# A change to a kernel

A Trainium2 kernel in raw Bass. Each change is traced through the code before it is run; then its result is given, and at the end why.

## The inputs

The reference program's inputs, by name, type and shape:

~~~text
L0_attn_a_x: float32 [8, 512, 128]
L0_attn_a_Wq: float32 [128, 128]
L0_attn_a_bq: float32 [128]
L0_attn_a_Wk: float32 [128, 128]
L0_attn_a_bk: float32 [128]
L0_attn_a_Wv: float32 [128, 128]
L0_attn_a_bv: float32 [128]
L0_attn_a_Wo: float32 [128, 128]
L0_attn_a_bo: float32 [128]
L0_attn_a_decay_param: float32 []
L0_attn_b_Wq: float32 [128, 128]
L0_attn_b_bq: float32 [128]
L0_attn_b_Wk: float32 [128, 128]
L0_attn_b_bk: float32 [128]
L0_attn_b_Wv: float32 [128, 128]
L0_attn_b_bv: float32 [128]
L0_attn_b_Wo: float32 [128, 128]
L0_attn_b_bo: float32 [128]
L0_attn_b_head_mask: float32 [16]
L0_ffn_centroids: float32 [8, 128]
L0_ffn_ln_g: float32 [8, 128]
L0_ffn_ln_b: float32 [8, 128]
L0_ffn_w1: float32 [8, 512, 128]
L0_ffn_b1: float32 [8, 512]
L0_ffn_w2: float32 [8, 128, 512]
L0_ffn_b2: float32 [8, 128]
~~~

## The kernel

This version passes the check below. Parts that the changes do not touch are left out, as marked.

~~~python
import concourse.bass as bass
from concourse import mybir
from contextlib import ExitStack
F32 = mybir.dt.float32
F32R = mybir.dt.float32r
I32 = mybir.dt.int32
ALU = mybir.AluOpType
ACT = mybir.ActivationFunctionType
AX = mybir.AxisListType
D = 128
B, S = 8, 512
C = S // 128
NT = B * C
E, F = 8, 512
FC = F // 128
TILES = NT + E - 1
H, HD = 16, 8
G = 4
SETS = H // G
# ... lines 20 to 24 left out
def wait(eng, sem, per, b):
    if isinstance(b, int) and b < 0:
        return
    eng.wait_ge(sem, per * (b + 1))
def at_least(eng, sem, value):
    if isinstance(value, int) and value <= 0:
        return
    eng.wait_ge(sem, value)
def apart(eng, sem, value, passed):
    if isinstance(value, int) and value <= 0:
        return
    eng.wait_ge(sem, value)
    eng.sem_inc(passed, 1)
class Round:
    def __init__(self, b, half, par):
        self.b, self.half, self.par = b, half, par
# ... lines 41 to 60 left out
def hybrid(nc, x_in, Wq_a, bq_a, Wk_a, bk_a, Wv_a, bv_a, Wo_a, bo_a, decay,
# ... lines 62 to 64 left out
    with ctx:
        def sb(name, shape, dt=F32, c=ctx):
            return c.enter_context(nc.sbuf_tensor(name, shape, dt))
        early = ExitStack()
        held = []
        def sem(name):
            if held is None:
                return ctx.enter_context(nc.semaphore(name))
            held.append(early.enter_context(nc.semaphore(name)))
            return held[-1]
        PS = ctx.enter_context(nc.psum_tensor("PS", [128, 8, 512], F32))
        bank = [PS[:, i, :] for i in range(8)]
        quad = [b_.rearrange("p (c d) -> p c d", c=C) for b_ in bank]
        sorted_x = nc.dram_tensor("sorted_x", [TILES * 128, D], F32, kind="Internal").ap()
        sorted_y = nc.dram_tensor("sorted_y", [TILES * 128, D], F32, kind="Internal").ap()
        dve_passed, pool_passed, sp_passed = (ctx.enter_context(nc.semaphore(n))
                                              for n in ("dve_passed", "pool_passed", "sp_passed"))
        X = sb("X", [128, NT, D])
        XH = sb("XH", [128, NT, D])
        AFF = sb("AFF", [128, NT, E])
# ... lines 85 to 92 stand in the diff
        ID = CON[:, 0:128]
        LOW = CON[:, 128:256]
# ... lines 95 to 102 left out
        ONES = sb("ONES", [128, 128])
# ... lines 104 to 107 left out
        WB = sb("WB", [128, 4, D])
        REP = sb("REP", [128, 4, D])
# ... lines 110 to 115 stand in the diff
            W1U = sb("W1U", [128, 2, F], c=c0)
            B1E = sb("B1E", [128, E, FC], c=c0)
            B1R = sb("B1R", [128, 2, FC, D], c=c0)
            B2R = sb("B2R", [128, E, D], c=c0)
            SM = sb("SMALL", [61, D], c=c0)
            HM = sb("HM", [1, H], c=c0)
            u_mask, u_maskv = sem("u_mask"), sem("u_maskv")
            WBN = sb("WBN", [128, 4, D], c=c0)
            DT = sb("DT", [128, 4], c=c0)
            u_con, u_small, u_w, u_rep, u_b2 = (sem("u_" + n) for n in ("con", "small", "w", "rep", "b2"))
            u_w1n = [sem(f"u_w1n{i}") for i in range(2)]
            u_w2n = [sem(f"u_w2n{i}") for i in range(2)]
            u_col, u_colv, u_wbt, u_wbv = sem("u_col"), sem("u_colv"), sem("u_wbt"), sem("u_wbv")
            u_w1t, u_w1u, u_w1g, u_w2t, u_w2v = (sem("u_" + n) for n in ("w1t", "w1u", "w1g", "w2t", "w2v"))
            u_b1, u_b1e, u_b1r, u_c2, u_c2v = (sem("u_" + n) for n in ("b1", "b1e", "b1r", "c2", "c2v"))
            u_dec, u_e, u_ones, u_zero, u_xz = (sem("u_" + n) for n in ("dec", "e", "ones", "zero", "xz"))
            ZERO = sb("ZERO", [128, D], c=c0)
            block = c0.enter_context(nc.Block())
            @block.sync
            def _(sp):
                sp.dma_start(CON[:, :], consts).then_inc(u_con, 16)
# ... lines 137 to 145 stand in the diff
                    wait(sp, u_w1t, 1, r.b - 2)
# ... lines 147 to 154 left out
                sp.dma_start(sorted_x.rearrange("(t p) d -> p t d", p=128),
                             ZERO[:, :][:, None, :].broadcast_to([128, TILES, D])).then_inc(u_xz, 16)
                sp.wait_ge(u_xz, 16)
            @block.scalar
            def _(act):
                for k, w in enumerate((Wq_a, Wk_a, Wv_a, Wo_a)):
                    act.dma_start(WA[:, k, :], w).then_inc(u_w, 16)
                for k, v in enumerate((bv_a, bo_a, bv_b, bo_b)):
                    act.dma_start(REP[:, k, :], v[None, :].broadcast_to([128, D])).then_inc(u_rep, 16)
                act.dma_start(B2R[:, :, :], b2[None, :, :].broadcast_to([128, E, D])).then_inc(u_b2, 16)
                act.dma_start(DT[:, 0:1], decay[None, :].broadcast_to([128, 1])).then_inc(u_rep, 16)
# ... lines 166 to 172 stand in the diff
                    act.wait_ge(u_w1t, r.b + 1)
                    wait(act, u_b1, 1, r.b - 2)
                    wait(act, u_w1g, 1, r.b - 2)
                    nc.scalar.copy(W1U[:, r.par, :], bank[r.par][:, :]).then_inc(u_w1u, 1)
                    act.wait_ge(u_w2t, r.b + 1)
                    nc.scalar.copy(W2T[:, ds(r.b, 1), :, :].rearrange("p e c d -> p (e c) d"),
                                   quad[2 + r.par]).then_inc(u_w2v, 1)
                rounds(act, 0, 2, 8, 7, take)
            @block.gpsimd
            def _(pool):
                nc.gpsimd.memset(ONES[:, :], 1.0).then_inc(u_ones, 1)
                pool.wait_ge(u_mask, 16)
                nc.gpsimd.tensor_copy(SM[0:1, :].rearrange("o (h d) -> o h d", h=H),
                                      HM[:, :, None].broadcast_to([1, H, HD])).then_inc(u_maskv, 1)
                nc.gpsimd.memset(ZERO[:, :], 0.0).then_inc(u_zero, 1)
            @block.vector
            def _(dve):
                dve.wait_ge(u_col, 1)
                nc.vector.tensor_copy(COL[:, :], bank[0][:, 0:61]).then_inc(u_colv, 1)
# ... lines 192 to 201 left out
                def fold(r):
# ... lines 203 to 213 left out
                    nc.vector.tensor_copy(B1R[:, r.par, :, :],
                                          b1e[:, :, None].broadcast_to([128, FC, D])).then_inc(u_b1r, 1)
# ... lines 216 to 224 left out
            def _(pe):
                pe.wait_ge(u_con, 16)
                pe.wait_ge(u_small, 128)
                pe.wait_ge(u_maskv, 1)
                nc.tensor.transpose(bank[0][:, 0:61], SM[:, :], ID[0:61, 0:61]).then_inc(u_col, 1)
# ... lines 230 to 234 left out
                pe.wait_ge(u_wbv, 2)
# ... lines 236 to 263 left out
        with ExitStack() as c1:
# ... lines 265 to 283 left out
            x_here = [sem(f"a_x_here{i}") for i in range(2)]
            (stats, aggr, veps, rstd, u_done, xbo, uT, uTv, q_mm, qv, qd, k_mm, ke, kr, kt, v_mm, vv,
             s_mm, sm, kT_mm, kp, U_mm, mem, r_mm, rtv, o_mm, x1, stats1, aggr1, chain1, rstd1, u1, base,
             u1T_mm, u1Tv, aff_mm, affv) = (sem("a_" + n) for n in (
                 "stats aggr veps rstd u xbo uT uTv q qv qd k ke kr kt v vv s sm kT kp U mem r rtv o x1 "
                 "stats1 aggr1 chain1 rstd1 u1 base u1T u1Tv aff affv").split())
            block = c1.enter_context(nc.Block())
            LO, HI, END = 3, 7, 9
            @block.sync
            def _(sp):
                def load(r):
                    wait(sp, x_here[r.par], 16, r.half - 1)
                    sp.dma_start(X[:, ds(C * r.b, C), :],
                                 x_in[ds(r.b, 1), :, :].rearrange("o (c p) d -> p (o c) d", p=128)
                                 ).then_inc(x_here[r.par], 16)
                rounds(sp, 0, 2, 8, 7, load)
            @block.vector
            def _(dve):
# ... lines 302 to 345 left out
                def step(t):
# ... lines 347 to 367 left out
                    if t.within(B):
# ... lines 369 to 374 left out
                        dve.wait_ge(v_mm, r.b + 1)
                        nc.vector.tensor_tensor(V[r.par][:, :, :], quad[3],
                                                BVA[:, None, :].broadcast_to([128, C, D]), ALU.add).then_inc(vv, 1)
# ... lines 378 to 390 left out
            def _(pool):
# ... lines 392 to 438 left out
            def _(act):
                def step(t):
                    if t.within(B):
                        r = t
                        act.wait_ge(uT, r.b + 1)
                        wait(act, v_mm, 1, r.b - 2)
                        nc.scalar.copy(UT[r.par][:, :], bank[0][:, :]).then_inc(uTv, 1)
                    if (t + -1).within(B):
# ... lines 447 to 449 left out
                        nc.scalar.mul(KP[r.par][:, :, :], quad[3], DEC[:, 128:129]).then_inc(kp, 1)
                    if t.within(B):
# ... lines 452 to 455 left out
                        nc.scalar.activation(QT[r.par][:, :], bank[1][:, :], ACT.Identity, bias=BQA).then_inc(qv, 1)
                        act.wait_ge(k_mm, r.b + 1)
                        wait(act, kt, 1, r.b - 2)
                        nc.scalar.activation(KE[r.par][:, :], bank[2][:, :], ACT.Exp, bias=BKA).then_inc(ke, 1)
                        nc.scalar.activation(KR[r.par][:, :], bank[2][:, :], ACT.Relu, bias=BKA).then_inc(kr, 1)
                    if (t + -1).within(B):
# ... lines 462 to 464 left out
                        nc.scalar.copy(RT[r.par][:, :], bank[5][:, :]).then_inc(rtv, 1)
                    if (t + -2).within(B):
# ... lines 467 to 469 left out
                        nc.scalar.copy(U1T[r.par][:, :], bank[0][:, :]).then_inc(u1Tv, 1)
                rounds(act, 0, LO, HI, END, step)
            @block.tensor
            def _(pe):
                def step(t):
# ... lines 475 to 519 left out
                    if f.within(B):
# ... lines 521 to 524 left out
                        i.then_inc(v_mm, 1)
# ... lines 526 to 553 left out
        if upto == 1:
            with ExitStack() as cd:
                dd = sem("dd")
                block = cd.enter_context(nc.Block())
                @block.sync
                def _(sp):
                    for k, t in enumerate((X[:, :, :], XH[:, :, :])):
                        sp.dma_start(dbg[k].rearrange("(t p) d -> p t d", p=128), t).then_inc(dd, 16)
                    sp.dma_start(dbg[2, :, 0:8].rearrange("(t p) d -> p t d", p=128), AFF[:, :, :]).then_inc(dd, 16)
                    sp.dma_start(dbg[2, 0:128, 8:72], W1T[:, 3, 0:64]).then_inc(dd, 16)
                    sp.dma_start(dbg[2, 128:256, 8:72], C2[:, 3, 0:64]).then_inc(dd, 16)
# ... lines 565 to 572 stand in the diff
                EQ = sb(f"EQ{tag}", [128, NT, E], c=c)
                KEY = sb(f"KEY{tag}", [128, NT, E], c=c)
# ... lines 575 to 588 left out
                amax, exd, onehot, counts, chain, pos = (sem(f"r{tag}_{n}") for n in
                                                         ("amax", "exd", "onehot", "counts", "chain", "pos"))
                idx_here, xs_here = sem(f"r{tag}_idx"), sem(f"r{tag}_xs")
                sent = [sem(f"r{tag}_sent{i}") for i in range(2)]
                block = c.enter_context(nc.Block())
                code = CODE[:, None, :].broadcast_to([128, NT, E])
                @block.vector
                def _(dve):
# ... lines 597 to 631 left out
                    link(nc.vector.tensor_tensor(CMP[:, :, :], ROW39[0:1, :, None].broadcast_to([1, TILES, E - 1]),
                                                 CUM[0:1, None, 0:E - 1].broadcast_to([1, TILES, E - 1]),
# ... lines 634 to 636 left out
                    dve.wait_ge(pos, 1)
                    def stage(r):
# ... lines 639 to 644 stand in the diff
                    nc.scalar.activation(EX[:, :], AM[:, :], ACT.Exp, scale=-1.0).then_inc(exd, 1)
                    def stage(r):
                        at_least(act, sent[r.par], 16 * C * r.half)
                        nc.scalar.copy(XS[r.par][:, :, :], XH[:, ds(C * r.b, C), :]).then_inc(xs_here, 1)
                    rounds(act, 0, 2, 8, 7, stage)
                @block.tensor
                def _(pe):
                    pe.wait_ge(onehot, 1)
                    oh = OH[:, :, :].rearrange("p e t -> p (e t)")
                    nc.tensor.matmul(bank[0][:, 0:E * NT], LOW, oh, start=True, stop=True)
                    nc.tensor.matmul(bank[1][:, 0:E * NT], ONES[:, :], oh, start=True, stop=True).then_inc(counts, 1)
                @block.gpsimd
                def _(pool):
                    def send(r):
                        pool.wait_ge(idx_here, r.b + 1)
                        apart(pool, xs_here, r.b + 1, pool_passed)
                        for c_ in range(C):
                            nc.gpsimd.indirect_dma_start(
                                sorted_x, bass.IndirectOffsetOnAxis(ap=IDX[r.par][:, c_:c_ + 1], axis=0),
                                XS[r.par][:, c_, :], None).then_inc(sent[r.par], 16)
                    rounds(pool, 0, 2, 8, 7, send)
# ... lines 666 to 672 stand in the diff
                XT = [sb(f"f{tag}_xt{i}", [128, 128], c=c) for i in range(NB)]
                HM = [sb(f"f{tag}_h{i}", [128, FC, 128], c=c) for i in range(NB)]
                Y = [sb(f"f{tag}_y{i}", [128, D], c=c) for i in range(NB)]
                x_in_ = [sem(f"f{tag}_xin{i}") for i in range(NB)]
                w_in = [sem(f"f{tag}_win{i}") for i in range(NB)]
                y_out = [sem(f"f{tag}_yout{i}") for i in range(NB)]
                xt_mm, xtv, h_mm, hv, y_mm, yv = (sem(f"f{tag}_" + n) for n in ("xt", "xtv", "h", "hv", "y", "yv"))
                XB, HB, YB = (0, 1, 0), (3, 4, 5), (2, 6, 7)
                block = c.enter_context(nc.Block())
# ... lines 682 to 696 left out
                def _(sp):
                    def load(t, use, k):
                        at_least(sp, xt_mm, t - 2)
                        sp.dma_start(XT_IN[k][:, :], sorted_x[ds(128 * t, 128), :]).then_inc(x_in_[k], 16)
                        e = expert(sp, t)
                        at_least(sp, h_mm, t - 2)
                        sp.dma_start(W1B[k][:, :], W1T[:, ds(e, 1), :].rearrange("p e f -> p (e f)")
                                     ).then_inc(w_in[k], 16)
                    tiles(sp, load, 0)
                @block.gpsimd
                def _(pool):
                    def store(t, use, k):
                        pool.wait_ge(yv, t + 1)
                        nc.gpsimd.dma_start(sorted_y[ds(128 * t, 128), :], Y[k][:, :]).then_inc(y_out[k], 16)
                    tiles(pool, store, 0)
                    for k in range(NB):
                        pool.wait_ge(y_out[k], 16 * TILES // NB)
                @block.scalar
                def _(act):
                    def step(t, use, k):
                        act.wait_ge(xt_mm, t + 1)
                        at_least(act, h_mm, t - 2)
                        nc.scalar.copy(XT[k][:, :], bank[XB[k]][:, 0:128]).then_inc(xtv, 1)
                    tiles(act, step, 0)
                @block.vector
                def _(dve):
                    def step(t, use, k):
                        z = back(t, use, k, 0)
                        if z:
                            e = expert(dve, z[0])
                            dve.wait_ge(h_mm, z[0] + 1)
                            at_least(dve, y_mm, z[0] - 2)
                            nc.vector.tensor_tensor(
                                HM[k][:, :, :], quad[HB[k]],
                                NB1[:, ds(e, 1), :].rearrange("p e c -> p (e c)")[:, :, None]
                                .broadcast_to([128, FC, 128]), ALU.max).then_inc(hv, 1)
                        z = back(t, use, k, 1)
                        if z:
                            e = expert(dve, z[0])
                            dve.wait_ge(y_mm, z[0] + 1)
                            at_least(dve, y_out[z[2]], 16 * z[1])
                            nc.vector.tensor_tensor(Y[z[2]][:, :], bank[YB[z[2]]][:, 0:D],
                                                    C2[:, ds(e, 1), :].rearrange("p e d -> p (e d)"),
                                                    ALU.add).then_inc(yv, 1)
                    tiles(dve, step, 1)
                @block.tensor
                def _(pe):
                    def step(t, use, k):
                        z = back(t, use, k, 0)
                        if z:
                            pe.wait_ge(x_in_[k], 16 * (use + 1))
                            at_least(pe, xtv, t - (0, 2, 1)[k])
                            nc.tensor.transpose(bank[XB[k]][:, 0:128], XT_IN[k][:, :], ID).then_inc(xt_mm, 1)
# ... lines 750 to 760 left out
                        if z:
# ... lines 762 to 765 left out
                            for f in range(FC):
                                m = nc.tensor.matmul(bank[YB[kk]][:, 0:D], HM[kk][:, f, :],
                                                     W2T[:, ds(e, 1), f, :].rearrange("p e d -> p (e d)"),
                                                     start=(f == 0), stop=(f == FC - 1))
                            m.then_inc(y_mm, 1)
                    tiles(pe, step, 2)
        def attention():
            with ExitStack() as c:
# ... lines 774 to 798 stand in the diff
                 u3T_mm, u3Tv, aff_mm, affv) = (sem("b_" + n) for n in (
                     "idx x2 xbo stats aggr veps rstd u2 u2T u2Tv q qf k kf q_parts k_parts "
                     "q_stack k_stack v vv mx_mm mx mh mhl ones_in s exps av o_v "
# ... lines 802 to 807 stand in the diff
                gath = [sem(f"b_gath{i}") for i in range(2)]
                O, MISC = bank[6], bank[7]
                MQ = quad[7]
                SLOTS = SETS * C
# ... lines 812 to 816 left out
                def misc_free(pe, t, k):
                    for back_ in range(1, 3 * SLOTS):
# ... lines 819 to 825 left out
                        at_least(pe, signal, per * r.b + s + 1)
                        return
                def m_slot(t, k):
                    return (t, 2 + k // C) if k < SLOTS // 2 else (t + 1, k // C - 2)
                FIRST, LO, HI, END = -2, 2, 6, 8
# ... lines 831 to 853 stand in the diff
                            r = t + ahead
                            if not r.within(B):
                                continue
                            if what == "q":
                                stack(r, QS, (QHI, QHI, QLO), q_parts, q_stack)
                            if what == "k":
                                stack(r, KS, (KHI, KLO, KHI), k_parts, k_stack)
# ... lines 861 to 876 stand in the diff
                                GA[r.par][:, c_, :], None, sorted_y,
                                bass.IndirectOffsetOnAxis(ap=IDX[r.par][:, c_:c_ + 1], axis=0)
                            ).then_inc(gath[r.par], 16)
                    def maxima(r, s):
                        pool.wait_ge(mx, SLOTS * G * r.b + C * G * (s + 1))
# ... lines 882 to 889 stand in the diff
                        wait(pool, u2, 1, r.b - 2)
# ... lines 891 to 894 left out
                    def rstd_out(r):
# ... lines 896 to 906 left out
                        op(tt[:, 6, :], tt[:, 5, :], EPS1, ALU.add)
# ... lines 908 to 914 stand in the diff
                        nc.gpsimd.tensor_tensor(lo[:, :], full[:, :], hi[:, :].bitcast(F32),
                                                ALU.subtract).then_inc(done, 1)
                    def step(t):
                        for k in range(SLOTS):
                            if k == 0 and (t + 2).within(B):
                                gather(t + 2)
                            if k == 2 and (t + -1).within(B):
                                r = t + -1
                                pool.wait_ge(otr_v, SETS * (r.b + 1))
                                wait(pool, att_mm, 1, r.b - 1)
                                nc.gpsimd.tensor_tensor(ATB[r.par][:, :, :], AT[r.par][:, :, :],
                                                        BVB[:, None, :].broadcast_to([128, C, D]),
                                                        ALU.add).then_inc(atb, 1)
# ... lines 928 to 941 left out
                            if k == 13 and (t + -1).within(B):
# ... lines 943 to 945 left out
                                nc.gpsimd.tensor_tensor(xb, xb, U3[r.par][:, :, :], ALU.add).then_inc(base, 1)
# ... lines 947 to 951 left out
                @block.vector
                def _(dve):
# ... lines 954 to 959 stand in the diff
                        dve.wait_ge(gath[r.par], 16 * C * (r.half + 1))
                        for c_ in range(C):
                            i = nc.vector.scalar_tensor_tensor(xs(r, c_), GA[r.par][:, c_, :],
                                                               ALPHA[:, ds(C * r.b + c_, 1)], xs(r, c_),
                                                               ALU.mult, ALU.add)
                        i.then_inc(x2, 1)
# ... lines 966 to 977 left out
                    def step(t):
                        for k in range(SLOTS):
# ... lines 980 to 982 left out
                            if r.within(B):
                                for g in range(G):
                                    n = SLOTS * G * r.b + C * G * s + G * (k % C) + g
                                    dve.wait_ge(mx_mm, n + 1)
# ... lines 987 to 990 left out
                            if what == "otr" and r.within(B):
                                n = SETS * r.b + s
                                rows = MQ.rearrange("p c (g a) -> p c g a", g=G)
                                dve.wait_ge(otr_mm, n + 1)
# ... lines 995 to 1001 stand in the diff
                                    ALU.mult).then_inc(otr_v, 1)
# ... lines 1003 to 1028 left out
                            if what == "aff" and r.within(B):
                                apart(dve, aff_mm, r.b + 1, dve_passed)
# ... lines 1031 to 1033 left out
                            if k == 4 and (t + 2).within(B):
                                add_ffn(t + 2)
# ... lines 1036 to 1042 stand in the diff
                                                                ALU.subtract, ALU.mult)
                                i.then_inc(u2, 1)
                    rounds(dve, FIRST, LO, HI, END, step)
                @block.scalar
                def _(act):
# ... lines 1048 to 1053 left out
                    def step(t):
                        for k in range(SLOTS):
                            if t.within(B):
                                r = t
                                for j in range(2):
                                    act.wait_ge(s_mm, 2 * SLOTS * r.b + 2 * k + j + 1)
                                    at_least(act, av, SLOTS * r.b + k - 1)
                                    nc.scalar.activation(P[k % 2][:, 2 * j:2 * j + 2, :], PS[:, 2 * j:2 * j + 2, :],
                                                         ACT.Exp, scale=SCALE).then_inc(exps, 1)
                            what, ahead, s = misc[k]
                            r = t + ahead
# ... lines 1065 to 1077 stand in the diff
                                    wait(act, q_parts, 1, r.b - 1)
                                    nc.scalar.activation(QF[:, :], MISC, ACT.Identity, bias=BQB).then_inc(qf, 1)
# ... lines 1080 to 1083 left out
                                if what == "v":
                                    act.wait_ge(v_mm, r.b + 1)
# ... lines 1086 to 1088 left out
                                if what == "att":
                                    act.wait_ge(att_mm, r.b + 1)
                                    wait(act, o_mm, 1, r.b - 1)
                                    nc.scalar.copy(ATT[r.par][:, :], MISC).then_inc(att_v, 1)
                                if what == "u3T":
                                    act.wait_ge(u3T_mm, r.b + 1)
                                    wait(act, aff_mm, 1, r.b - 1)
                                    nc.scalar.copy(U3T[r.par][:, :], MISC).then_inc(u3Tv, 1)
                            if k % C == 0:
                                r, s = (t, k // C - 1) if k else (t + -1, SETS - 1)
                                if r.within(B):
                                    n = SETS * r.b + s
                                    act.wait_ge(av, SLOTS * r.b + C * (s + 1))
                                    at_least(act, otr_mm, n - 1)
                                    nc.scalar.copy(OSB[s % 2][:, :], O).then_inc(o_v, 1)
                    rounds(act, FIRST, LO, HI, END, step)
                @block.tensor
                def _(pe):
                    pe.wait_ge(ones_in, 16 * 2 * G)
                    pe.wait_ge(vones, 1)
                    def products(r, k):
                        s, c_ = k // C, k % C
                        if c_ == 0:
                            at_least(pe, o_v, SETS * r.b + s)
                            if k == 0:
                                pe.wait_ge(vv, r.b + 1)
                        pe.wait_ge(exps, 2 * (SLOTS * r.b + k + 1))
# ... lines 1116 to 1119 left out
                    def step(t):
                        for k in range(SLOTS):
                            for j in range(2):
# ... lines 1123 to 1147 stand in the diff
                            if r.within(B):
                                misc_free(pe, t, k)
                                if what == "u2T":
# ... lines 1151 to 1153 left out
                                    i.then_inc(u2T_mm, 1)
# ... lines 1155 to 1160 left out
                                if what == "mt":
# ... lines 1162 to 1168 stand in the diff
                                    pe.wait_ge(u2Tv, r.b + 1)
                                    nc.tensor.matmul(MISC, WB[:, 0 if what == "q" else 1, :], U2T[r.par][:, :],
                                                     start=True, stop=True).then_inc(q_mm if what == "q" else k_mm, 1)
                                if what == "v":
# ... lines 1173 to 1175 left out
                                    i.then_inc(v_mm, 1)
                                if what == "att":
                                    pe.wait_ge(atb, r.b + 1)
# ... lines 1179 to 1203 left out
        def finish():
            with ExitStack() as c:
                IDX = [sb(f"z_IDX{i}", [128, C], I32, c=c) for i in range(2)]
                GA = [sb(f"z_GA{i}", [128, C, D], c=c) for i in range(2)]
                idx_here, done = sem("z_idx"), sem("z_done")
                gath = [sem(f"z_gath{i}") for i in range(2)]
                stored = sem("z_stored")
                block = c.enter_context(nc.Block())
                @block.gpsimd
                def _(pool):
                    def gather(r):
                        wait(pool, done, 1, r.b - 2)
                        apart(pool, idx_here, r.b + 1, pool_passed)
                        for c_ in range(C):
                            nc.gpsimd.indirect_dma_start(
                                GA[r.par][:, c_, :], None, sorted_y,
                                bass.IndirectOffsetOnAxis(ap=IDX[r.par][:, c_:c_ + 1], axis=0)
                            ).then_inc(gath[r.par], 16)
                    rounds(pool, 0, 2, 8, 7, gather)
                @block.vector
                def _(dve):
                    def index(r):
                        apart(dve, gath[r.par], 16 * C * r.half, dve_passed)
                        nc.vector.tensor_copy(IDX[r.par][:, :], POS[:, ds(C * r.b, C)]).then_inc(idx_here, 1)
                    def add(r):
                        if (r + 1).within(B):
                            index(r + 1)
                        dve.wait_ge(gath[r.par], 16 * C * (r.half + 1))
                        for c_ in range(C):
                            xs = X[:, ds(C * r.b + c_, 1), :].rearrange("p o d -> p (o d)")
                            i = nc.vector.scalar_tensor_tensor(xs, GA[r.par][:, c_, :],
                                                               ALPHA[:, ds(C * r.b + c_, 1)], xs,
                                                               ALU.mult, ALU.add)
                        i.then_inc(done, 1)
                    index(Round(0, 0, 0))
                    rounds(dve, 0, 1, 7, 7, add)
                @block.sync
                def _(sp):
                    def store(r):
                        sp.wait_ge(done, r.b + 1)
                        sp.dma_start(out[ds(r.b, 1), :, :].rearrange("o (c p) d -> p (o c) d", p=128),
                                     X[:, ds(C * r.b, C), :]).then_inc(stored, 16)
                    rounds(sp, 0, 2, 8, 7, store)
                    sp.wait_ge(stored, 16 * B)
        def dump(n, parts):
            with ExitStack() as cd:
                dd = sem("dd")
                cd.enter_context(nc.allow_non_contiguous_dma(reason="debug"))
                block = cd.enter_context(nc.Block())
                @block.sync
                def _(sp):
                    for o, i in parts:
                        sp.dma_start(o, i).then_inc(dd, 16)
                    sp.wait_ge(dd, 16 * len(parts))
        with nc.Block() as block:
            @block.gpsimd
            def _(pool):
                for s in held:
# ... lines 1262 to 1273 stand in the diff
        attention()
        if upto == 4:
# ... lines 1276 to 1283 stand in the diff
        'L0_attn_b_Wk', 'L0_attn_b_bk', 'L0_attn_b_Wv', 'L0_attn_b_bv', 'L0_attn_b_Wo', 'L0_attn_b_bo',
# ... lines 1285 to 1319 left out
~~~

## The check

Each version is built for the chip and then run in the instruction-level simulator with its race detector on. The run must end, and the outputs must be finite and agree with the reference within bounds. A version can fail by a data race, a semaphore race, a deadlock, NaN or inf, wrong values, a read of memory that it has not written, or a refusal by the build. The simulator fills memory that was never written with NaN and refuses most reads of bytes that still belong to an earlier tile.

## Change 1, to the kernel above

~~~diff
--- before.py
+++ after.py
@@ -85,8 +85,6 @@
         POS = sb("POS", [128, NT], I32)
         ALPHA = sb("ALPHA", [128, NT])
         TE = sb("TE", [1, TILES], I32)
-        W1T = sb("W1T", [128, E, F])
-        W2T = sb("W2T", [128, E, FC, D])
         NB1 = sb("NB1", [128, E, FC])
         C2 = sb("C2", [128, E, D])
         CON = sb("CON", [128, 1080])
@@ -110,6 +108,11 @@
         DEC = sb("DEC", [128, 129])
         DROW = sb("DROW", [128, 129])
         BVA, BOA, BVB, BOB = (REP[:, k, :] for k in range(4))
+        weights = ExitStack()
+        W1T = sb("W1T", [128, E, F], c=weights)
+        W2T = sb("W2T", [128, E, FC, D], c=weights)
+        w1_dram = nc.dram_tensor("w1_kept", [128, E * F], F32, kind="Internal").ap()
+        w2_dram = nc.dram_tensor("w2_kept", [128, E * F], F32, kind="Internal").ap()
         with ExitStack() as c0:
             W1N = sb("W1N", [128, 2, FC, D], c=c0)
             W2N = sb("W2N", [128, 2, F], c=c0)
@@ -137,9 +140,13 @@
                 sp.dma_start(HM[:, :], head_mask[None, :]).then_inc(u_mask, 16)
                 rows = [(ln_g, 1, 9), (ln_b, 9, 17), (b1.rearrange("e (c f) -> (e c) f", c=FC), 17, 49),
                         (cent, 49, 57), (bq_a[None, :], 57, 58), (bk_a[None, :], 58, 59),
-                        (bq_b[None, :], 59, 60), (bk_b[None, :], 60, 61)]
+                        ]
                 for src, a, z in rows:
                     sp.dma_start(SM[a:z, :], src).then_inc(u_small, 16)
+                with nc.allow_non_contiguous_dma(reason="256 numbers"):
+                    for src, a in ((bq_b, 59), (bk_b, 60)):
+                        sp.dma_start(SM[a:a + 1, :].rearrange("o (x s) -> o x s", s=SETS),
+                                     src[None, :].rearrange("o (s x) -> o x s", s=SETS)).then_inc(u_small, 16)
                 for k, w in enumerate((Wq_b, Wk_b, Wv_b, Wo_b)):
                     sp.dma_start(WBN[:, k, :], w).then_inc(u_w, 16)
                 def load(r):
@@ -166,7 +173,10 @@
                 act.wait_ge(u_rep, 80)
                 nc.scalar.activation(DT[:, 1:2], DT[:, 0:1], ACT.Exp, scale=-1.0).then_inc(u_e, 1)
                 act.wait_ge(u_wbt, 1)
-                nc.scalar.copy(WB[:, 0:3, :], quad[1][:, 0:3, :]).then_inc(u_wbv, 1)
+                for k in range(2):
+                    nc.scalar.copy(WB[:, k, :].rearrange("p (g d s) -> p g s d", g=G, s=SETS),
+                                   quad[1][:, k, :].rearrange("p (s g d) -> p g s d", g=G, s=SETS))
+                nc.scalar.copy(WB[:, 2, :], quad[1][:, 2, :]).then_inc(u_wbv, 1)
                 act.wait_ge(u_colv, 1)
                 nc.scalar.mul(WB[:, 3, :], quad[1][:, 3, :], MASKH).then_inc(u_wbv, 1)
                 def take(r):
@@ -565,8 +575,9 @@
                     sp.dma_start(dbg[2, 256:384, 8:40], NB1[:, :, :].rearrange("p e c -> p (e c)")).then_inc(dd, 16)
                     sp.wait_ge(dd, 96)
             return
-        def route(tag):
+        def route(tag, W1T, W2T):
             with ExitStack() as c:
+                w_kept = sem(f"r{tag}_w")
                 AM = sb(f"AM{tag}", [128, NT], c=c)
                 EX = sb(f"EX{tag}", [128, NT], c=c)
                 EX1 = sb(f"EX1{tag}", [128, NT], c=c)
@@ -639,6 +650,12 @@
                         apart(dve, sent[r.par], 16 * C * r.half, dve_passed)
                         nc.vector.tensor_copy(IDX[r.par][:, :], POS[:, ds(C * r.b, C)]).then_inc(idx_here, 1)
                     rounds(dve, 0, 2, 8, 7, stage)
+                @block.sync
+                def _(sp):
+                    for kept, w in ((w1_dram, W1T[:, :, :].rearrange("p e f -> p (e f)")),
+                                    (w2_dram, W2T[:, :, :, :].rearrange("p e c d -> p (e c d)"))):
+                        sp.dma_start(*((kept, w) if tag == 1 else (w, kept))).then_inc(w_kept, 16)
+                    sp.wait_ge(w_kept, 32)
                 @block.scalar
                 def _(act):
                     act.wait_ge(amax, 1)
@@ -666,7 +683,7 @@
                     for i in range(2):
                         pool.wait_ge(sent[i], 16 * C * B // 2)
         NB = 3
-        def experts(tag):
+        def experts(tag, W1T, W2T):
             with ExitStack() as c:
                 XT_IN = [sb(f"f{tag}_x{i}", [128, D], c=c) for i in range(NB)]
                 W1B = [sb(f"f{tag}_w{i}", [128, F], c=c) for i in range(NB)]
@@ -774,25 +791,27 @@
                 def two(name, shape, dt=F32):
                     return [sb(f"b_{name}{i}", shape, dt, c=c) for i in range(2)]
                 IDX = two("IDX", [128, C], I32)
-                GA = two("GA", [128, C, D])
+                GA = [sb("b_GA", [128, C, D], c=c)] * 2
                 st, mv, st3, mv3 = two("st", [128, C, 6]), two("mv", [128, C, 2]), two("st3", [128, C, 6]), \
                     two("mv3", [128, C, 2])
                 tmp = two("tmp", [128, 8, C])
-                U2, U2T = two("U2", [128, C, D]), two("U2T", [128, S])
+                U2, U2T = [sb("b_U2", [128, C, D], c=c)] * 2, [sb("b_U2T", [128, S], c=c)] * 2
                 QF, KF = sb("b_QF", [128, S], c=c), sb("b_KF", [128, S], c=c)
                 QHI, QLO = sb("b_QHI", [128, S], F32R, c=c), sb("b_QLO", [128, S], F32R, c=c)
                 KHI, KLO = sb("b_KHI", [128, S], F32R, c=c), sb("b_KLO", [128, S], F32R, c=c)
-                QS, KS = two("QS", [128, SETS, S], F32R), two("KS", [128, SETS, S], F32R)
+                QS, KS = two("QS", [128, SETS, S], F32R), two("KS", [128, SETS, G, S], F32R)
+                ZERO = sb("b_ZERO", [G, S], c=c)
                 VA = two("VA", [128, C, H, AUG])
                 NM = two("NM", [128, SETS, C, G])
                 MH = two("MH", [128, SETS, C, G], F32R)
-                MHL = two("MHL", [128, SETS, C, G, 2])
+                MHL = two("MHL", [128, SETS, C, 2, G])
                 MTS = [sb(f"b_MTS{i}", [2 * G, S], F32R, c=c) for i in range(2)]
                 P = two("P", [128, G, S])
                 OSB = two("OSB", [128, S])
                 RC = two("RC", [128, C, G])
-                AT, ATB, ATT = two("AT", [128, C, D]), two("ATB", [128, C, D]), two("ATT", [128, S])
-                U3, U3T = two("U3", [128, C, D]), two("U3T", [128, S])
+                AT, ATB = [sb("b_AT", [128, C, D], c=c)] * 2, [sb("b_ATB", [128, C, D], c=c)] * 2
+                ATT, U3 = [sb("b_ATT", [128, S], c=c)] * 2, [sb("b_U3", [128, C, D], c=c)] * 2
+                U3T = [sb("b_U3T", [128, S], c=c)] * 2
                 (idx_here, x2, xbo, stats, aggr, veps, rstd, u2, u2T_mm, u2Tv, q_mm, qf, k_mm, kf, q_parts, k_parts,
                  q_stack, k_stack, v_mm, vv, mx_mm, mx, mh, mhl, ones_in, s_mm, exps, av, o_v,
                  otr_mm, rc, otr_v, atb, att_mm, att_v, o_mm, x3, stats3, aggr3, chain3, rstd3, u3, base,
@@ -802,6 +821,7 @@
                      "otr rc otr_v atb att att_v o x3 stats3 aggr3 chain3 rstd3 u3 base "
                      "u3T u3Tv aff affv").split())
                 mt_mm = sem("b_mt_mm")
+                k_zero, q_clear = sem("b_k_zero"), sem("b_q_clear")
                 q_hi, k_hi, vones, va_zero = sem("b_q_hi"), sem("b_k_hi"), sem("b_vones"), sem("b_va_zero")
                 mt_v = sem("b_mt_v")
                 mrow = [sem(f"b_mrow{s}") for s in range(SETS)]
@@ -831,23 +851,28 @@
                 block = c.enter_context(nc.Block())
                 @block.sync
                 def _(sp):
+                    sp.wait_ge(k_zero, 1)
                     for p in range(2):
                         for g in range(G):
-                            sp.dma_start(KS[p][32 * g + 24:32 * g + 26, :, :].bitcast(F32)
-                                         .rearrange("r s (c k) -> r (s c) k", c=C),
-                                         ONES[0:2, None, :].broadcast_to([2, SETS * C, 128])
-                                         ).then_inc(ones_in, 16)
+                            for s in range(SETS):
+                                sp.dma_start(KS[p][32 * g + 24:32 * g + 26, s, g, :].bitcast(F32)
+                                             .rearrange("r (c k) -> r c k", c=C),
+                                             ONES[0:2, None, :].broadcast_to([2, C, 128])).then_inc(ones_in, 16)
                     def stack(r, dst, parts, src_ready, done):
                         apart(sp, src_ready, r.b + 1, sp_passed)
-                        apart(sp, done, 16 * 3 * G * SETS * r.b, sp_passed)
+                        apart(sp, done, 16 * 3 * G * r.b, sp_passed)
                         apart(sp, s_mm, 2 * SLOTS * (r.b - 1), sp_passed)
                         for n, part in enumerate(parts):
                             for g in range(G):
+                                z = slice(32 * g + 8 * n, 32 * g + 8 * n + 8)
+                                to = dst[r.par][z, :, :] if dst is QS else dst[r.par][z, :, g, :]
+                                sp.dma_start(to.bitcast(F32), part[32 * g:32 * g + 32, :].bitcast(F32)
+                                             ).then_inc(done, 16)
+                        if dst is QS:
+                            for m in range(2):
                                 for s in range(SETS):
-                                    a = 32 * s + 8 * g
-                                    z = 32 * g + 8 * n
-                                    sp.dma_start(dst[r.par][z:z + 8, s, :].bitcast(F32),
-                                                 part[a:a + 8, :].bitcast(F32)).then_inc(done, 16)
+                                    sp.dma_start(QS[r.par][24 + m:128:32, s, :].bitcast(F32), ZERO[:, :]
+                                                 ).then_inc(q_clear, 16)
                     def step(t):
                         for k in range(SLOTS):
                             what, ahead, s = misc[k]
@@ -861,16 +886,17 @@
                             if what == "mt":
                                 n = SETS * r.b + s
                                 apart(sp, mt_v, n + 1, sp_passed)
-                                apart(sp, mrow[s], 16 * G * r.b, sp_passed)
-                                for g in range(G):
-                                    sp.dma_start(QS[r.par][32 * g + 24:32 * g + 26, s, :].bitcast(F32),
-                                                 MTS[s % 2][2 * g:2 * g + 2, :].bitcast(F32)
+                                apart(sp, mrow[s], 32 * r.b, sp_passed)
+                                at_least(sp, mx_mm, SLOTS * G * r.b + C * G * (s + 1))
+                                for m in range(2):
+                                    sp.dma_start(QS[r.par][24 + m:128:32, s, :].bitcast(F32),
+                                                 MTS[s % 2][G * m:G * m + G, :].bitcast(F32)
                                                  ).then_inc(mrow[s], 16)
                     rounds(sp, FIRST, LO, HI, END, step)
                 @block.gpsimd
                 def _(pool):
                     def gather(r):
-                        wait(pool, x2, 1, r.b - 2)
+                        wait(pool, x2, 1, r.b - 1)
                         apart(pool, idx_here, r.b + 1, pool_passed)
                         for c_ in range(C):
                             nc.gpsimd.indirect_dma_start(
@@ -882,8 +908,8 @@
                         apart(pool, mt_mm, SETS * (r.b - 2) + s + 1, pool_passed)
                         nc.gpsimd.tensor_copy(MH[r.par][:, s, :, :], NM[r.par][:, s, :, :]).then_inc(mh, 1)
                         apart(pool, mh, SETS * r.b + s + 1, pool_passed)
-                        nc.gpsimd.tensor_copy(MHL[r.par][:, s, :, :, 0], MH[r.par][:, s, :, :].bitcast(F32))
-                        nc.gpsimd.tensor_tensor(MHL[r.par][:, s, :, :, 1], NM[r.par][:, s, :, :],
+                        nc.gpsimd.tensor_copy(MHL[r.par][:, s, :, 0, :], MH[r.par][:, s, :, :].bitcast(F32))
+                        nc.gpsimd.tensor_tensor(MHL[r.par][:, s, :, 1, :], NM[r.par][:, s, :, :],
                                                 MH[r.par][:, s, :, :].bitcast(F32), ALU.subtract).then_inc(mhl, 1)
                     def rstd_in(r):
                         pool.wait_ge(aggr, r.b + 1)
@@ -908,7 +934,7 @@
                         op(tt[:, 3, :], tt[:, 6, :], MHALF, ALU.pow)
                         nc.gpsimd.tensor_tensor(tt[:, 7, :], tt[:, 3, :], tt[:, 2, :], ALU.mult).then_inc(rstd3, 1)
                     def parts(r, full, hi, lo, ready, stacked, first, done):
-                        wait(pool, stacked, 16 * 3 * G * SETS, r.b - 1)
+                        wait(pool, stacked, 16 * 3 * G, r.b - 1)
                         apart(pool, ready, r.b + 1, pool_passed)
                         nc.gpsimd.tensor_copy(hi[:, :], full[:, :]).then_inc(first, 1)
                         pool.wait_ge(first, r.b + 1)
@@ -954,6 +980,10 @@
                     for p in range(2):
                         i = nc.vector.memset(VA[p][:, :, :, :], 0.0)
                     i.then_inc(va_zero, 1)
+                    for p in range(2):
+                        nc.vector.memset(KS[p][:, :, :, :].bitcast(F32), 0.0)
+                        nc.vector.memset(QS[p][:, :, :].bitcast(F32), 0.0)
+                    nc.vector.memset(ZERO[:, :], 0.0).then_inc(k_zero, 1)
                     def xs(r, c_):
                         return X[:, ds(C * r.b + c_, 1), :].rearrange("p o d -> p (o d)")
                     def add_ffn(r):
@@ -995,7 +1025,7 @@
                                 nc.vector.reciprocal(RC[s % 2][:, :, :], rows[:, :, :, HD]).then_inc(rc, 1)
                                 dve.wait_ge(rc, n + 1)
                                 if s == 0:
-                                    wait(dve, atb, 1, r.b - 2)
+                                    wait(dve, atb, 1, r.b - 1)
                                 nc.vector.tensor_tensor(
                                     AT[r.par][:, :, 32 * s:32 * s + 32].rearrange("p c (g d) -> p c g d", g=G),
                                     rows[:, :, :, 0:HD], RC[s % 2][:, :, :, None].broadcast_to([128, C, G, HD]),
@@ -1036,7 +1066,7 @@
                             if k == 8 and (t + 2).within(B):
                                 r = t + 2
                                 dve.wait_ge(rstd, r.b + 1)
-                                wait(dve, u2T_mm, 1, r.b - 2)
+                                wait(dve, u2T_mm, 1, r.b - 1)
                                 for c_ in range(C):
                                     i = nc.vector.tensor_scalar(U2[r.par][:, c_, :], xs(r, c_),
                                                                 mv[r.par][:, c_, 0:1], tmp[r.par][:, 0, c_:c_ + 1],
@@ -1065,13 +1095,13 @@
                             if r.within(B):
                                 if what == "u2T":
                                     act.wait_ge(u2T_mm, r.b + 1)
-                                    wait(act, v_mm, 1, r.b - 2)
+                                    wait(act, v_mm, 1, r.b - 1)
                                     nc.scalar.copy(U2T[r.par][:, :], MISC).then_inc(u2Tv, 1)
                                 if what == "mt":
                                     n = SETS * r.b + s
                                     act.wait_ge(mt_mm, n + 1)
                                     sb_, rb = (s - 2, r.b) if s >= 2 else (s + 2, r.b - 1)
-                                    at_least(act, mrow[sb_], 16 * G * (rb + 1))
+                                    at_least(act, mrow[sb_], 32 * (rb + 1))
                                     nc.scalar.copy(MTS[s % 2][:, :], MISC[0:2 * G, :]).then_inc(mt_v, 1)
                                 if what == "q":
                                     act.wait_ge(q_mm, r.b + 1)
@@ -1123,25 +1153,24 @@
                                 if t.within(B):
                                     r, s, c_ = t, k // C, k % C
                                     if c_ == 0 and j == 0:
-                                        pe.wait_ge(mrow[s], 16 * G * (r.b + 1))
+                                        pe.wait_ge(mrow[s], 32 * (r.b + 1))
                                     at_least(pe, exps, 2 * (SLOTS * r.b + k) + j - 1)
                                     for g in (2 * j, 2 * j + 1):
-                                        i = nc.tensor.matmul(bank[g], KS[r.par][32 * g:32 * g + 26, s,
-                                                                                128 * c_:128 * c_ + 128],
-                                                             QS[r.par][32 * g:32 * g + 26, s, :],
-                                                             start=True, stop=True)
+                                        i = nc.tensor.matmul(bank[g], KS[r.par][:, s, g, 128 * c_:128 * c_ + 128],
+                                                             QS[r.par][:, s, :], start=True, stop=True)
                                     i.then_inc(s_mm, 1)
                                 r, s = m_slot(t, k)
                                 if r.within(B):
                                     if k == SLOTS // 2 and j == 0:
-                                        pe.wait_ge(q_stack, 16 * 3 * G * SETS * (r.b + 1))
-                                        pe.wait_ge(k_stack, 16 * 3 * G * SETS * (r.b + 1))
+                                        pe.wait_ge(q_stack, 16 * 3 * G * (r.b + 1))
+                                        pe.wait_ge(k_stack, 16 * 3 * G * (r.b + 1))
+                                        pe.wait_ge(q_clear, 16 * 2 * SETS * (r.b + 1))
                                     for g in (2 * j, 2 * j + 1):
                                         n = SLOTS * G * r.b + C * G * s + G * (k % C) + g
                                         at_least(pe, mx, n - 1)
                                         qt = 128 * (k % C)
-                                        nc.tensor.matmul(bank[4 + g % 2], QS[r.par][32 * g:32 * g + 24, s, qt:qt + 128],
-                                                         KS[r.par][32 * g:32 * g + 24, s, :],
+                                        nc.tensor.matmul(bank[4 + g % 2], QS[r.par][:, s, qt:qt + 128],
+                                                         KS[r.par][:, s, g, :],
                                                          start=True, stop=True).then_inc(mx_mm, 1)
                             what, ahead, s = misc[k]
                             r = t + ahead
@@ -1162,7 +1191,7 @@
                                     pe.wait_ge(mhl, SETS * r.b + s + 1)
                                     for c_ in range(C):
                                         i = nc.tensor.transpose(MQ[0:2 * G, c_, :],
-                                                                MHL[r.par][:, s, c_, :, :].rearrange("p g r -> p (g r)"),
+                                                                MHL[r.par][:, s, c_, :, :].rearrange("p m g -> p (m g)"),
                                                                 ID)
                                     i.then_inc(mt_mm, 1)
                                 if what in ("q", "k"):
@@ -1262,12 +1291,13 @@
                     pool.sem_clear(s)
         held = None
         early.close()
-        route(1)
+        route(1, W1T, W2T)
         if upto == 2:
             return dump(2, [(dbg[0], sorted_x[0:4096, :]), (dbg[1, :, 0:1].rearrange("(t p) o -> p (t o)", p=128), ALPHA[:, :]),
                             (dbg[1, 0:1, 64:103], TE[:, :].bitcast(F32)),
                             (dbg[2, :, 0:1].rearrange("(t p) o -> p (t o)", p=128), POS[:, :].bitcast(F32))])
-        experts(1)
+        experts(1, W1T, W2T)
+        weights.close()
         if upto == 3:
             return dump(3, [(dbg[0], sorted_y[0:4096, :]), (dbg[1, 0:896], sorted_y[4096:, :]),
                             (dbg[2, :, 0:1].rearrange("(t p) o -> p (t o)", p=128), POS[:, :].bitcast(F32))])
@@ -1276,8 +1306,10 @@
             return dump(4, [(dbg[k].rearrange("(t p) d -> p t d", p=128), t) for k, t in
                             enumerate((X[:, :, :], XH[:, :, :]))] +
                         [(dbg[2, :, 0:8].rearrange("(t p) d -> p t d", p=128), AFF[:, :, :])])
-        route(2)
-        experts(2)
+        W1T = sb("W1T2", [128, E, F])
+        W2T = sb("W2T2", [128, E, FC, D])
+        route(2, W1T, W2T)
+        experts(2, W1T, W2T)
         finish()
 _INS = ['L0_attn_a_x', 'L0_attn_a_Wq', 'L0_attn_a_bq', 'L0_attn_a_Wk', 'L0_attn_a_bk', 'L0_attn_a_Wv',
         'L0_attn_a_bv', 'L0_attn_a_Wo', 'L0_attn_a_bo', 'L0_attn_a_decay_param', 'L0_attn_b_Wq', 'L0_attn_b_bq',
~~~

### Trace

1. Hunks in order.
 - W1T and W2T (16 KiB a partition each) move to an ExitStack `weights`. `w1_dram` and `w2_dram` are new.
 - The bq_b and bk_b rows of SM are loaded permuted. WB 0 and 1 are copied permuted on ScalarE.
 - `route` gains weight arguments, a semaphore `w_kept` and a SP block. `experts` gains the arguments.
 - In attention, GA, U2, U2T, AT, ATB, ATT, U3 and U3T become single buffers. KS gains a G dimension, ZERO is new, and MHL becomes (m, g).
 - `k_zero` and `q_clear` are new. The ones DMAs are split by set, the stacks merged, the mrow DMAs merged, and several waits go from b-2 to b-1.
 - Score and maximum matmuls take all 128 partitions.
 - `weights.close()` comes after experts(1). W1T2 and W2T2 are allocated after attention.

2. Does the setup count still match? `rows` has 6 entries and the new loop adds 2, so u_small reaches 8*16 = 128, which is what `pe.wait_ge(u_small, 128)` asks. SM[59, 4x+s] takes bq_b[32s+x]. With x = 8g+d the channel is 32g+4d+s, and the WB view "(g d s)" says the same. The copies have shape [128, 4, 4, 8] on both sides. Three ScalarE instructions precede the first u_wbv increment; ScalarE's queue is strict FIFO, so the increment on the third follows the other two. Bias and weight agree.

3. Are the kept weights present before they are read? In route(1) SP writes W1T and W2T to DRAM and waits for w_kept 32, two DMAs. In route(2), under a separate semaphore, it loads them into W1T2 and W2T2 and waits for 32 again before its part of the block ends. experts(2) receives those objects. The bytes have a writer under the right name.

4. Does space grow? KS goes from 2*8 to 2*32 KiB (+48), and ZERO adds 2. The weights free 32 and the eight halved buffers free 8*2 = 16. Net growth in attention is 2 KiB, and the total cannot be formed from the printed lines.

5. Do the stacks put the right values in the right rows? QF partition 32g+4d+s goes from `part[32 * g:32 * g + 32, :]`, [32, 512], to QS[32g+8n+d, s, :], [8, 4, 512]. Both sides hold 16384 elements in the order d, s, column. Per block there are 3*G = 12 DMAs, and the waits use `16 * 3 * G` in the stack, in `parts` and in PE. KS for head g is nonzero only on rows 32g..32g+25, since DVE zeroes all of KS first, so the other heads' Q rows are multiplied by zero. Products are right once every row has landed.

6. Does the 128-row maximum pick up rows 24 and 25? KS holds ones there, so QS must hold zeros. The clears are 2*SETS = 8 DMAs a block, 128 increments, and PE waits `16 * 2 * SETS * (r.b + 1)`. The mrow write to set s comes only after mx_mm reaches 64b+16(s+1), so after that set's maxima. Can clears of block b+1 fill the wait for block b? For a middle b, SP first waits for s_mm of 32b, which PE reaches after k = 15 of step b-1; PE passed block b's clear wait at k = 8 of that step. For block 1 the s_mm value is 0 and places no wait. There the order rests on q_parts, which needs q_mm of block 1; its place in `misc` is among left-out lines. No fault is shown here.

7. The mrow count: two DMAs give 32 a block and set. PE, ScalarE and SP all use 32. MTS row 4m+g goes to QS partition 32g+24+m, which is what the slice `24+m:128:32` selects in order of g, and MHL was reordered to (m, g) to match.

8. Single buffers: gather waits for x2 of b-1, U2 for u2T_mm of b-1, U2T for v_mm of b-1, AT for atb of b-1. ATT and U3T already waited for o_mm and aff_mm of b-1, ATB for att_mm of b-1. U3's write is in left-out lines, so that one stays undecided.

9. The ones. SP now runs p in 2, g in 4, s in 4, one DMA each with `.then_inc(ones_in, 16)`: 32 DMAs, 512 in all. Before, there were 2*G = 8 DMAs and 128. Is the consumer changed? PE still starts with `pe.wait_ge(ones_in, 16 * 2 * G)`, which is 128, and no hunk touches that line. So the wait asks for a quarter of the increments.

10. Which increments can meet 128? All 32 DMAs are issued after one `sp.wait_ge(k_zero, 1)` with no wait between them. The Trainium skill, on why a DMA counts by 16, says that DMAs in flight on one semaphore can fill each other's counts, and that completion is not FIFO per issuing engine. Any mixture of partial counts can therefore release PE, and 384 further increments arrive unordered with that wait. This is met at PE's first instruction of the attention block.

11. The later waits, for k_stack, q_stack and q_clear, are on other semaphores, raised by other DMAs of the same SP queue. PE reads KS[:, s, g, :] with rows 24 and 25 in the first maximum of block 0, whose zero Q rows would hide a late one in value, and then in the scores, where a missing one would drop the subtracted maximum. KS was zeroed, so it is not a read of unwritten memory.

12. Ranking. The under-counted `ones_in` wait is certain on every schedule, since 512 increments aim at a wait of 128. The wait itself comes before any matmul on those bytes, so an ambiguous semaphore wait is the likeliest first report. The forecast is a semaphore race at `pe.wait_ge(ones_in, 16 * 2 * G)`.

Verdict before the run: it fails with a semaphore race (chance of passing: 5 in 100).

### Result

The version failed with a semaphore race.

~~~text
SemaphoreRace: PE (I-7355) waits for semaphore $222 b_ones_in >= 128, which can be met by SP (I-3428) (incremented it to 16), SP (I-3429) (incremented it to 32), SP (I-3430) (incremented it to 48), SP (I-3431) (incremented it to 64), SP (I-3432) (incremented it to 80), SP (I-3433) (incremented it to 96), SP (I-3434) (incremented it to 112), SP (I-3435) (incremented it to 128) and also by SP (I-3431) (incremented it to 64), SP (I-3432) (incremented it to 80), SP (I-3433) (incremented it to 96), SP (I-3434) (incremented it to 112), SP (I-3435) (incremented it to 128), SP (I-3436) (incremented it to 144), SP (I-3437) (incremented it to 160), SP (I-3438) (incremented it to 176): on hardware the wait may pass after either.
~~~

## Trying a fix

Steps 9 and 10 found this: PE (I-7355) waits for `b_ones_in` >= 128. The message lists SP I-3428 to I-3435, and alternatively I-3431 to I-3438. The SP loop over `SETS` issues 32 DMAs, worth 512, so the wait needs the factor `SETS`.

~~~diff
--- before.py
+++ after.py
@@ -1135,5 +1135,5 @@
                 @block.tensor
                 def _(pe):
-                    pe.wait_ge(ones_in, 16 * 2 * G)
+                    pe.wait_ge(ones_in, 16 * 2 * G * SETS)
                     pe.wait_ge(vones, 1)
                     def products(r, k):
~~~

The wait becomes 16 * 2 * 4 * 4 = 512, the total of all 32 DMAs, so no subset can meet it and every ones row lands before PE reads `KS`. No space or other count changes. The printed counts for `mrow`, `q_clear` and the stacks agree. What remains is a fault that the first one hid, chiefly the single `U3` buffer, whose write is left out, or the order of the clears of block 1. Chance of passing: 85 in 100.

The patched version passed the check.

The run confirms that a wait for 512, the total of the 32 ones DMAs, removes the race and that the check finds no second fault; the patched version was not run on a chip. The patch cures the fault. It gives up no part of the change; PE now waits for all the ones rows, as it did before the change. The forecast names the left-out `U3` write and the order of the clears as open, and claims nothing about them.

## Why change 1 failed

A wait for at least a count is safe when each increment it does not count is ordered after the wait or after the increments it counts. The message gives the check's side of this rule, and the Trainium skill's page on DMA gives the hardware side. Before the change the wait asked for the whole total, so no increment was left over. On a chip PE may pass this wait before rows of `KS` hold ones. PE still waits for `q_stack`, `k_stack` and `q_clear`, raised by later DMAs of the same SP queue, before it first reads `KS`. No run showed wrong scores.

The trace in hindsight. Step 9 decided it, by recounting 32 DMAs and 512 increments against an unchanged 128, and step 10 gave the reason that the wait is ambiguous; both hold. In the patched version 512 covers every ones DMA. The pass also closes, for the simulator, two doubts: the order of the `q_clear` increments for block 1 in step 6, which rests on left-out `misc` lines, and the single U3 buffer in step 8, whose write is left out. Neither is settled for a chip. Whether the buffers fit, which step 4 left open, is settled by the build, which is made for the chip.

To carry over. When a change splits a group of DMAs into more DMAs on one semaphore, recount the total increments and look for the consumer's wait outside the diff; a wait below the total, with nothing to order the other increments after it or after the ones it counts, does not say which DMAs have landed.
